# A change to a kernel

A Trainium2 kernel in raw Bass. Each change is traced through the code before it is run; then its result is given, and at the end why.

## The inputs

The reference program's inputs, by name, type and shape:

~~~text
x: float32 [32, 64, 128]
ctx_1024: float32 [32, 64, 128]
fside_BxSx3_0: float32 [32, 64, 3]
L0_attn_gain: float32 []
L0_attn_w_q: float32 [128, 128]
L0_attn_w_k: float32 [128, 128]
L0_attn_w_v: float32 [128, 128]
L0_attn_w_o: float32 [128, 128]
L0_xattn_Wq: float32 [128, 128]
L0_xattn_bq: float32 [128]
L0_xattn_Wk: float32 [128, 128]
L0_xattn_bk: float32 [128]
L0_xattn_Wv: float32 [128, 128]
L0_xattn_bv: float32 [128]
L0_xattn_Wo: float32 [128, 128]
L0_xattn_bo: float32 [128]
L0_ffn_w_gate: int32 [384, 128]
L0_ffn_w_up: int32 [384, 128]
L0_ffn_w_down: int32 [128, 384]
L1_attn_w_q: float32 [128, 128]
L1_attn_s_q: float32 []
L1_attn_b_q: float32 [128]
L1_attn_w_k: float32 [128, 128]
L1_attn_s_k: float32 []
L1_attn_b_k: float32 [128]
L1_attn_w_v: float32 [128, 128]
L1_attn_s_v: float32 []
L1_attn_b_v: float32 [128]
L1_attn_w_o: float32 [128, 128]
L1_attn_s_o: float32 []
L1_attn_b_o: float32 [128]
L1_xattn_Wq: float32 [128, 128]
L1_xattn_bq: float32 [128]
L1_xattn_Wk: float32 [128, 128]
L1_xattn_bk: float32 [128]
L1_xattn_Wv: float32 [128, 128]
L1_xattn_bv: float32 [128]
L1_xattn_Wo: float32 [128, 128]
L1_xattn_bo: float32 [128]
L1_xattn_P: float32 [16, 16]
L1_ffn_w_gate: float32 [384, 128]
L1_ffn_w_up: float32 [384, 128]
L1_ffn_w_down: float32 [128, 384]
L2_attn_w_attn: float32 [128, 384]
L2_attn_w_proj: float32 [128, 128]
L2_xattn_ln_m_g: float32 [128]
L2_xattn_ln_m_b: float32 [128]
L2_xattn_ln_l_g: float32 [128]
L2_xattn_ln_l_b: float32 [128]
L2_xattn_Wq: float32 [128, 1024]
L2_xattn_Wkv: float32 [128, 2048]
L2_xattn_Wout: float32 [1024, 128]
L2_ffn_base_w: float32 [128, 128]
L2_ffn_base_b: float32 [128]
L2_ffn_lora_A: float32 [8, 128, 16]
L2_ffn_lora_B: float32 [8, 16, 128]
L2_ffn_router_w: float32 [8, 128]
L2_ffn_router_b: float32 [8]
L3_attn_Wq: float32 [128, 128]
L3_attn_Wk: float32 [128, 128]
L3_attn_Wv: float32 [128, 128]
L3_attn_conv_q: float32 [128, 4]
L3_attn_conv_k: float32 [128, 4]
L3_attn_conv_v: float32 [128, 4]
L3_attn_Wb: float32 [128, 4]
L3_attn_fir_s: float32 [128, 3]
L3_attn_fir_m: float32 [128, 15]
L3_attn_fir_l: float32 [128, 64]
L3_attn_gW1: float32 [2688, 256]
L3_attn_gb1: float32 [256]
L3_attn_gW2: float32 [256, 20]
L3_attn_gb2: float32 [20]
L3_attn_log_tau: float32 [4]
L3_attn_eps_logit: float32 [4, 5]
L3_attn_norm_w: float32 [32]
L3_attn_Wo: float32 [128, 128]
L3_xattn_Wq: float32 [128, 128]
L3_xattn_bq: float32 [128]
L3_xattn_Wk: float32 [128, 128]
L3_xattn_bk: float32 [128]
L3_xattn_Wv: float32 [128, 128]
L3_xattn_bv: float32 [128]
L3_xattn_Wo: float32 [128, 128]
L3_xattn_bo: float32 [128]
L3_ffn_router_w: float32 [128, 8]
L3_ffn_w1: float32 [8, 128, 128]
L3_ffn_w2: float32 [8, 128, 128]
L3_ffn_shared_gate_up: float32 [128, 256]
L3_ffn_shared_down: float32 [128, 128]
L3_ffn_shared_gate_w: float32 [128, 1]
~~~

## The kernel

This version passes the check below. Parts that the changes do not touch are left out, as marked.

~~~python
from contextlib import ExitStack
import numpy as np
import concourse.bass as bass
from concourse import mybir
ALU = mybir.AluOpType
ACT = mybir.ActivationFunctionType
AX = mybir.AxisListType.X
F32 = mybir.dt.float32
I32 = mybir.dt.int32
P = 128
SEQ = 64
B = 32
NTOK = B * SEQ
NT = NTOK // P
NS = 2
TS = 2
ST = TS * P
SQ = ST // SEQ
NITER = NT // (NS * TS)
H, HD = 16, 8
GR = 4
H2, D2 = 16, 64
KV2 = 2 * SEQ
# ... lines 24 to 27 left out
PERIODS = np.geomspace(0.01, 1.0, 4).astype(np.float32)
INV_FREQ = (2.0 * np.pi / PERIODS).astype(np.float32)
PI_A, PI_B = 6.28125, 0.0019340515136718750
PI_C = float(2 * np.pi - PI_A - PI_B)
def constants():
    i = np.arange(P)[:, None]
    j = np.arange(P)[None, :]
    c = {}
    c["ident"] = (i == j)
    h, f = np.arange(2 * 32)[None, :] // 32, np.arange(2 * 32)[None, :] % 32
    c["key_sums"] = (i // 64 == f // 16) & ((f // HD) % 2 == h)
    c["causal"] = (i % SEQ <= j % SEQ)
    c["within"] = (i % SEQ <= np.arange(SEQ)[None, :])
    i64, j64 = i % 64, np.arange(64)[None, :]
# ... lines 42 to 45 left out
    c["halves"] = ((i // 32) % 2 == np.arange(2)[None, :])
    c["ident32"] = (i % 32 == np.arange(32)[None, :])
    c["head_bias"] = np.where(i // HD == j // HD, 0.0, -1e30)
    c["parity"] = ((i // HD) % 2 == np.arange(2)[None, :])
    c["pair"] = ((i // (2 * HD)) % 2 == np.arange(2)[None, :])
    c["headsel"] = (i // 32 == np.arange(4)[None, :])
    d = np.arange(P) % HD
    rows = np.arange(8)[:, None]
    c["sin_sel"] = np.pad(np.where(rows == d % 4, np.where(d < 4, -1.0, 1.0), 0.0), ((0, P - 8), (0, 0)))
    c["cos_sel"] = np.pad((rows - 4 == d % 4) * 1.0, ((0, P - 8), (0, 0)))
    k = np.arange(156)[None, :]
# ... lines 57 to 62 stand in the diff
    c["half_pi"] = np.full((P, 1), np.pi / 2)
    c["one_row"] = np.ones((P, P))
    return {n: np.ascontiguousarray(a, dtype=np.float32) for n, a in c.items()}
def offsets(widths):
    at, n = {}, 0
    for name, w in widths:
        at[name] = (n, w)
        n += w
    return at, n
CONST_W = [(n, a.shape[1]) for n, a in constants().items()]
A_W = [("L0a_gain", 1)] + [(f"L0x_{n}", w) for n, w in (("Wq", P), ("Wk", P), ("Wv", P), ("Wo", P), ("bq", 1),
# ... lines 74 to 76 left out
      [(f"L1x_{n}", w) for n, w in (("Wq", P), ("Wk", P), ("Wv", P), ("Wo", P), ("bq", 1), ("bk", 1), ("bv", 1),
       ("bo", P), ("P", H))]
# ... lines 79 to 97 left out
    def up(self, name=None):
        self.n += 1
        if name:
            assert name not in self.made, name
            self.made[name] = self.n
        return self.sem, 1
    def at(self, name):
        return self.sem, self.known[self.label, name] if self.known else 1
    def now(self):
        return self.sem, self.n
# ... lines 108 to 113 left out
def bc(ap, axis, n):
    u = ap.unsqueeze(axis)
    shape = list(u.shape)
    shape[axis] = n
    return u.to_broadcast(shape)
# ... lines 119 to 127 left out
def decoder(nc, x, ctx_in, coords, const_d, aw_d, raw_d, intw_d, cw_d, stat_d, fd_d, out, known):
    es = ExitStack()
    with es:
        def sb(name, shape, dt=F32):
            return es.enter_context(nc.sbuf_tensor(name, shape, dt))
        def sem(name):
            return es.enter_context(nc.semaphore(name))
        X = sb("X", [P, NT, P])
        CT = sb("CT", [P, NTOK])
        CN = sb("CN", [P, NTOK])
        ROT = sb("ROT", [P, 2, NTOK])
        XT = ROT[:, 0, :]
        CC = sb("CC", [P, NCONST])
        PA = sb("PA", [P, NFD])
# ... lines 142 to 145 left out
        WC = sb("WC", [P, NCW])
        G1S = sb("G1S", [P, 256])
        AR = sb("AR", [P, NS, ARENA])
        MASKS = sb("MASKS", [P, 24])
        SM = sb("SM", [P, 64])
        PR5 = sb("PR5", [P, 44])
        PS = [es.enter_context(nc.psum_tensor(f"PS{s}", [P, 4, 512], F32)) for s in range(NS)]
        T, A, V, G, S = nc.tensor, nc.scalar, nc.vector, nc.gpsimd, nc.sync
        engine_names = ("pe", "act", "dve", "pool")
        main = Stream([sem(f"{e}_main") for e in engine_names], "main", known)
        streams = [Stream([sem(f"{e}_stream{s}") for e in engine_names], s, known)
                   for s in range(NS)]
        pair = Stream([sem(f"{e}_pair") for e in engine_names], "pair", known)
        SC = sb("SC", [P, NS, 640])
        for s, st in enumerate(streams):
            st.s, st.ps, st.ar = s, PS[s], AR[:, s, :]
            st.x = sb(f"x{s}", [P, TS, P])
            st.xn = sb(f"xn{s}", [P, TS, P])
            st.xb = sb(f"xb{s}", [P, TS, P])
            st.xt = sb(f"xt{s}", [P, ST])
            st.ct = sb(f"ct{s}", [P, ST])
# ... lines 167 to 173 stand in the diff
        small = {}
        o = NAW + 22 * P
        for name, w in (("bn6", 6 * NT), ("mv2", 2 * NT), ("rstd", NT), ("s9", 36), ("r9", 36), ("th", 4 * NT),
                        ("nn", 4 * NT), ("sc8", 8 * NT)):
            small[name] = PA[:, o:o + w]
            o += w
        assert o <= NFD
        bn6, mv2, th, nn, sc8 = (small[n].rearrange("p (t k) -> p t k", t=NT) for n in ("bn6", "mv2", "th", "nn", "sc8"))
        rstd, s9, r9 = (small[n] for n in ("rstd", "s9", "r9"))
        AM = sb("AM", [P, 16])
        SCB = sb("SCB", [P, 16])
        top = sb("top", [1, 1])
        def cc(name):
            o, w = CONST[name]
            return CC[:, o:o + w]
# ... lines 189 to 194 left out
        ident = cc("ident")
# ... lines 196 to 233 left out
        def vector_prologue():
# ... lines 235 to 243 left out
            V.tensor_reduce(s9[:, :], w9, AX, ALU.max, apply_absolute_value=True).then_inc(*v.up())
            V.wait_ge(*v.now())
            V.tensor_scalar(s9[:, :], s9[:, :], float(1 / 7.0), 1e-12, ALU.mult, ALU.max).then_inc(*v.up())
            V.wait_ge(*a.at("l0a.squares"))
            V.tensor_reduce(SM[:, 0:4], sq4, AX, ALU.add).then_inc(*v.up("l0a.sums"))
# ... lines 249 to 253 left out
            V.tensor_scalar(q9, q9, RND, RND, ALU.add, ALU.subtract).then_inc(*v.up())
# ... lines 255 to 269 left out
            for t in range(NT):
                V.tensor_scalar(cnt[:, t, :], ctok[:, t, :], mv2[:, t, 0:1], rstd[:, t:t + 1], ALU.subtract,
# ... lines 272 to 274 left out
            V.tensor_scalar(L0F[:, :, :], iw, float(np.float32(1.0 / 127.0)), None, ALU.mult).then_inc(*v.up())
            V.wait_ge(fs_there, 16)
            for n in range(4):
                V.tensor_scalar(th[:, :, n], fs[:, :, n % 3], float(INV_FREQ[n]), None, ALU.mult).then_inc(*v.up())
            V.wait_ge(*v.now())
            V.tensor_scalar(L0F[:, 6:9, :], L0F[:, 6:9, :], 0.5, None, ALU.mult).then_inc(*v.up())
            V.tensor_scalar(nn[:, :, :], th[:, :, :], float(1 / (2 * np.pi)), RND, ALU.mult, ALU.add).then_inc(*v.up())
            V.wait_ge(*v.now())
            V.tensor_scalar(nn[:, :, :], nn[:, :, :], RND, None, ALU.subtract).then_inc(*v.up())
# ... lines 284 to 292 left out
        def vector_masks(o, w, name, scaled):
            v = main.dve
            for k, (bias, scale, mask) in enumerate((("bq", "sq", "parity"), ("bk", "sk", "pair"))):
                for h in range(2):
                    c, mk = o + 4 * k + 2 * h, cc(mask)[:, h:h + 1]
                    if scaled:
                        V.tensor_tensor(MASKS[:, c:c + 1], mk, w(f"{name}_{scale}"), ALU.mult).then_inc(*v.up())
                    else:
                        V.tensor_copy(MASKS[:, c:c + 1], mk).then_inc(*v.up())
                    V.tensor_tensor(MASKS[:, c + 1:c + 2], mk, w(f"{name}_{bias}"), ALU.mult).then_inc(*v.up())
        def pool_prologue():
            v, g = main.dve, main.pool
            for st in streams:
                G.memset(st.vo[:, :, :, :, :], 0.0).then_inc(*g.up())
                for c in range(2):
# ... lines 308 to 313 stand in the diff
            G.wait_ge(*g.now())
            G.tensor_tensor(rstd[:, :], rstd[:, :], bc(cc("half_neg")[:, 0], 1, NT), ALU.pow).then_inc(*g.up("ctx.rstd"))
            G.wait_ge(*v.at("l0a.sums"))
            G.tensor_scalar(SM[:, 4:8], SM[:, 0:4], 1.0 / P, None, ALU.mult).then_inc(*g.up())
            G.wait_ge(*g.now())
            G.tensor_tensor(SM[:, 8:12], SM[:, 4:8], bc(cc("half_pos")[:, 0], 1, 4), ALU.pow).then_inc(*g.up("l0a.norms"))
        def tensor_prologue():
            p, a, v = main.pe, main.act, main.dve
            T.wait_ge(ctx_there, 16)
            T.wait_ge(cc_there, 16)
            for k in range(4):
                if k >= 2:
                    T.wait_ge(*a.at(f"ctx.columns{k - 2}"))
                for j in range(4):
                    m = T.transpose(PS[k % 2][:, 0, j * P:(j + 1) * P], ctok[:, 4 * k + j, :], ident)
# ... lines 329 to 331 left out
            for w in range(9):
                m = T.transpose(PS[1][:, 1 + w // 4, (w % 4) * P:(w % 4 + 1) * P], q9t[:, w, :], ident)
            m.then_inc(*p.up("l1f.weights_t"))
            T.wait_ge(*v.at("l0a.weights"))
            for w in range(4):
                m = T.transpose(PS[0][:, 1, w * P:(w + 1) * P], sq4[:, w, :], ident)
            m.then_inc(*p.up("l0a.weights_t"))
            T.wait_ge(*v.at("ctx.normed"))
            for k in range(4, 8):
                T.wait_ge(*a.at(f"ctx.columns{k - 2}"))
                for j in range(4):
                    m = T.transpose(PS[k % 2][:, 0, j * P:(j + 1) * P], cnt[:, 4 * (k - 4) + j, :], ident)
                m.then_inc(*p.up(f"ctx.columns{k}"))
            T.wait_ge(stat_there, 16)
            for n in range(20):
                m = T.matmul(PS[0][0:80, 2, 0:256], lhsT=cc("statsel")[:, 76 - 4 * n:156 - 4 * n],
                             rhs=stat[:, 256 * n:256 * n + 256], start=(n == 0), stop=(n == 19))
            m.then_inc(*p.up("gate.sums"))
        def scalar_prologue():
# ... lines 351 to 353 left out
            for k in range(4):
                A.wait_ge(*p.at(f"ctx.columns{k}"))
                A.copy(CT[:, 4 * k * P:4 * (k + 1) * P], PS[k % 2][:, 0, :]).then_inc(*a.up(f"ctx.columns{k}"))
# ... lines 357 to 362 left out
            A.copy(L0A[:, :, :], PS[0][:, 1, :].rearrange("p (w d) -> p w d", d=P)).then_inc(*a.up())
            for k in range(4, 8):
                A.wait_ge(*p.at(f"ctx.columns{k}"))
                A.copy(CN[:, 4 * (k - 4) * P:4 * (k - 3) * P], PS[k % 2][:, 0, :]).then_inc(*a.up(f"ctx.columns{k}"))
# ... lines 367 to 371 left out
            A.activation(sc8[:, :, 4:8], nn[:, :, :], ACT.Sin, scale=-1.0, bias=cc("half_pi")).then_inc(*a.up())
            A.wait_ge(*p.at("gate.sums"))
            A.copy(G1S[0:80, :], PS[0][0:80, 2, 0:256]).then_inc(*a.up())
# ... lines 375 to 379 left out
        def vector_norm(st, k):
# ... lines 381 to 389 left out
            for j in range(TS):
                V.tensor_scalar(st.xn[:, j, :], st.x[:, j, :], st.mv[:, j, 0:1], st.sc[:, 2 + j:3 + j], ALU.subtract,
                                ALU.mult).then_inc(*v.up(f"{k}.xn{j}"))
            yield
        def pool_norm(st, k, factor=1.0, eps=1e-5):
            g = st.pool
            G.wait_ge(*st.dve.at(f"{k}.var1"))
            G.tensor_scalar(st.sc[:, 0:TS], st.mv[:, :, 1], factor, eps, ALU.mult, ALU.add).then_inc(*g.up())
            G.wait_ge(*g.now())
            G.tensor_tensor(st.sc[:, 2:2 + TS], st.sc[:, 0:TS], cc("half_neg")[:, 0:TS], ALU.pow).then_inc(
# ... lines 400 to 402 left out
        def keep_clock(st, bank, first, second):
            for _ in range(second if st.s else first):
                T.matmul(st.ps[:, bank, 0:ST], lhsT=ident, rhs=CC[:, 0:ST], start=True, stop=True)
        def tensor_norm(st, k, early=()):
# ... lines 407 to 412 left out
            for j in range(TS):
                m = T.transpose(st.ps[:, 0, j * P:(j + 1) * P], st.xn[:, j, :], ident)
            m.then_inc(*st.pe.up(f"{k}.xt"))
            yield
        def scalar_norm(st, k, early=()):
# ... lines 418 to 421 left out
            A.copy(st.xt[:, :], st.ps[:, 0, 0:ST]).then_inc(*st.act.up(f"{k}.xt"))
            yield
        def tensor_values(st, k, src, weight, bank):
            w4_ = weight.rearrange("p (r g n) -> p r g n", r=GR, g=2)
            for q in range(SQ):
                for g in range(2):
                    m = T.matmul(st.ps[64 * g:64 * g + 64, bank, q * SEQ:(q + 1) * SEQ],
                                 lhsT=src[:, q * SEQ:(q + 1) * SEQ], rhs=w4_[:, :, g, :], start=True, stop=True)
            m.then_inc(*st.pe.up(f"{k}.values"))
        def scalar_values(st, k, bank):
            A.wait_ge(*st.pe.at(f"{k}.values"))
            for g in range(2):
                rows = slice(64 * g, 64 * g + 64)
# ... lines 435 to 479 stand in the diff
            out_ = st.ps[:, 0, 0:TS * H * (HD + 1)].rearrange("p (j r c h k) -> p j r c h k", j=TS, r=GR, c=2, h=2)
            vo = st.vo[:, :, :, :, :].rearrange("p (q r) c h k -> p q r c h k", q=SQ)
            for h in range(2):
                for q in range(SQ):
                    o = (r * SQ + q) * P + SEQ * h
                    rows = slice(64 * (q % 2), 64 * (q % 2) + 64)
                    m = T.matmul(out_[rows, q // 2, r, :, h, :], lhsT=AT[:, o:o + SEQ], rhs=vo[:, q, r, :, h, :],
# ... lines 487 to 500 stand in the diff
            if eps:
                V.tensor_scalar(rec, sums, eps, None, ALU.add).then_inc(*v.up())
                V.wait_ge(*v.now())
                V.reciprocal(rec, rec).then_inc(*v.up())
            else:
                V.reciprocal(rec, sums).then_inc(*v.up())
            V.wait_ge(*v.now())
            V.tensor_tensor(st.on[:, :, :].rearrange("p j (h d) -> p (j h) d", d=HD), weighed(st)[:, :, 0:HD],
                            bc(rec, 2, HD), ALU.mult).then_inc(*v.up(f"{k}.weighed"))
        def tensor_features(st, k):
            T.wait_ge(*st.dve.at(f"{k}.weighed"))
            for j in range(TS):
                m = T.transpose(st.ps[:, 1, j * P:(j + 1) * P], st.on[:, j, :], ident)
            m.then_inc(*st.pe.up(f"{k}.features"))
        def tensor_project(st, k, weight):
            for j in range(TS):
                m = T.matmul(st.ps[:, 3, j * P:(j + 1) * P], lhsT=st.ot[:, j * P:(j + 1) * P], rhs=weight,
                             start=True, stop=True)
            m.then_inc(*st.pe.up(f"{k}.out"))
        def vector_project(st, k, scale_o, res):
            V.wait_ge(*st.pe.at(f"{k}.out"))
            V.scalar_tensor_tensor(st.x[:, :, :], st.ps[:, 3, 0:ST].rearrange("p (j d) -> p j d", d=P), scale_o, res,
# ... lines 523 to 529 stand in the diff
                m.then_inc(*st.pe.up(f"{k}.keys"))
                tensor_values(st, k, src, w(f"{k}_Wv"), 1)
            own = src is st.xt
            yield from tensor_norm(st, k, early=() if own else (keys,))
            T.wait_ge(*st.act.at(f"{k}.xt"))
            if own:
                keys()
            for n, wn in enumerate(("Wq", "Wqp") if rope else ("Wq",)):
                m = T.matmul(ps[:, 0, n * ST:(n + 1) * ST], lhsT=w(f"{k}_{wn}"), rhs=st.xt[:, :], start=True, stop=True)
            m.then_inc(*st.pe.up(f"{k}.qk"))
# ... lines 540 to 557 stand in the diff
                km = ar[:, 2 * ST:4 * ST].rearrange("p (q h t) -> p q h t", q=SQ, h=2)
                T.wait_ge(*st.act.at(f"{k}.operands" if rope else f"{k}.values1"))
                T.wait_ge(*st.dve.at(f"{k}.operands"))
                for q in range(SQ):
                    for r in range(GR):
                        rows = slice(32 * r, 32 * r + 32)
                        m = T.matmul(ps[:, r, q * P:(q + 1) * P], lhsT=qm[rows, q, :, :], rhs=km[rows, q, :, :],
                                     start=True, stop=True)
# ... lines 566 to 586 stand in the diff
                        A.activation(km[:, :, h, :], ps[:, 2, 0:ST].rearrange("p (q t) -> p q t", q=SQ), ACT.Identity,
                                     scale=MASKS[:, o:o + 1], bias=MASKS[:, o + 1:o + 2]).then_inc(*a.up())
                scalar_values(st, k, 1)
            yield from scalar_norm(st, k, early=() if own else (keys,))
# ... lines 591 to 597 stand in the diff
                    if g % 8 >= 5:
                        A.activation(qp[:, :, g, :], qf.rearrange("p (q t) -> p q t", q=SQ), ACT.Copy,
                                     scale=mix[:, g:g + 1]).then_inc(*a.up(f"{k}.qp{g}"))
            elif rope:
                rq = ar[:, 4 * ST:8 * ST].rearrange("p (c n t) -> p c n t", c=2, n=2)
                qm = ar[:, 0:2 * ST].rearrange("p (q h t) -> p q h t", q=SQ, h=2)
                A.wait_ge(*st.dve.at(f"{k}.rotated"))
                for n, (dst, mask) in enumerate(((qm, "parity"), (km, "pair"))):
# ... lines 606 to 612 stand in the diff
            A.activation(st.ot[:, :], ps[:, 1, 0:ST], ACT.Identity, scale=scale_v, bias=w(f"{k}_bv")).then_inc(
                *a.up(f"{k}.biased"))
            yield
# ... lines 616 to 626 stand in the diff
                for g in range(H):
                    if g % 8 < 5:
                        V.tensor_scalar(qp[:, :, g, :], qf.rearrange("p (q t) -> p q t", q=SQ), mix[:, g:g + 1], None,
                                        ALU.mult).then_inc(*v.up(f"{k}.qp{g}"))
            else:
                qm = ar[:, 0:2 * ST].rearrange("p (q h t) -> p q h t", q=SQ, h=2)
                km = ar[:, 2 * ST:4 * ST].rearrange("p (q h t) -> p q h t", q=SQ, h=2)
                if rope is not None:
                    rq = ar[:, 4 * ST:8 * ST].rearrange("p (c n t) -> p c n t", c=2, n=2)
                    for c, biases in enumerate((("bq", "bk"), ("bqp", "bkp"))):
                        for n, bias in enumerate(biases):
                            V.scalar_tensor_tensor(rq[:, c, n, :], ps[:, 2 * n, c * ST:(c + 1) * ST], w(f"{k}_{bias}"),
# ... lines 639 to 641 left out
                        *v.up(f"{k}.rotated"))
                    V.wait_ge(*v.now())
                    for n, (dst, mask) in enumerate(((qm, "parity"), (km, "pair"))):
                        V.tensor_scalar(dst[:, :, 0, :], rq[:, 0, n, :].rearrange("p (q t) -> p q t", q=SQ),
                                        cc(mask)[:, 0:1], None, ALU.mult).then_inc(*v.up(f"{k}.operands" if n else None))
                else:
                    for h in range(2):
                        o = masks + 2 * h
                        V.tensor_scalar(qm[:, :, h, :], ps[:, 0, 0:ST].rearrange("p (q t) -> p q t", q=SQ),
# ... lines 651 to 657 stand in the diff
            yield
            V.wait_ge(*st.pool.at(f"{k}.xb"))
            vector_project(st, k, scale_o, st.xb[:, :, :])
            yield
        def pool_attention(st, k, w):
            yield from pool_norm(st, k)
            G.wait_ge(*st.dve.at(f"{k}.xn1"))
            G.tensor_tensor(st.xb[:, :, :], st.x[:, :, :], bc(w(f"{k}_bo"), 1, TS), ALU.add).then_inc(
                *st.pool.up(f"{k}.xb"))
            for _ in range(5):
                yield
        def tensor_l0_attention(st):
            k, ps, ar = "L0a", st.ps, st.ar
            w = L0A[:, :, :].rearrange("p w d -> p (w d)")
            qf = ar[:, 0:512].rearrange("p (j n) -> p j n", j=TS)
# ... lines 673 to 684 left out
            for q in range(SQ):
                rows = slice(SEQ * (q % 2), SEQ * (q % 2) + SEQ)
                m = T.matmul(ps[:, q % 2, (q // 2) * P:(q // 2 + 1) * P], lhsT=qf[rows, q // 2, 0:P],
                             rhs=qf[rows, q // 2, P:2 * P], start=True, stop=True)
            m.then_inc(*st.pe.up(f"{k}.scores"))
# ... lines 690 to 704 left out
        def scalar_l0_attention(st):
# ... lines 706 to 712 left out
            A.copy(ar[:, 1024:1024 + ST], ps[:, 2, 0:ST]).then_inc(*a.up())
            yield
            yield
            A.wait_ge(*st.dve.at(f"{k}.below"))
            A.activation(g4, g4, ACT.Exp, scale=0.125).then_inc(*a.up(f"{k}.exps"))
            yield
            A.wait_ge(*st.pe.at(f"{k}.mixed"))
            A.copy(ar[:, 2048:2560], ps[:, 3, :]).then_inc(*a.up(f"{k}.mixed"))
# ... lines 721 to 735 left out
        def vector_l0_attention(st):
# ... lines 737 to 742 left out
            mx = st.sc[:, 128:132].rearrange("p (a b) -> p a b", a=2)
# ... lines 744 to 746 left out
            V.tensor_reduce(ss, sq, AX, ALU.add).then_inc(*v.up())
# ... lines 748 to 751 left out
            V.tensor_scalar(ss, ss, float(1 / np.sqrt(HD)), 1e-4, ALU.mult, ALU.add).then_inc(*v.up())
# ... lines 753 to 755 left out
            V.tensor_tensor(qk, pq, bc(ss, 3, HD), ALU.mult).then_inc(*v.up(f"{k}.qk"))
            yield
            V.wait_ge(*st.pe.at(f"{k}.scores"))
            V.tensor_tensor(g4, ps[:, 0:2, 0:2 * P].rearrange("p a (b n) -> p a b n", b=2),
                            bc(bc(cc("head_bias"), 1, 2), 1, 2), ALU.add).then_inc(*v.up())
            V.wait_ge(*v.now())
            V.tensor_reduce(mx, g4, AX, ALU.max).then_inc(*v.up())
            V.wait_ge(*v.now())
            V.tensor_tensor(g4, g4, bc(mx, 3, P), ALU.subtract).then_inc(*v.up(f"{k}.below"))
            yield
            V.wait_ge(*st.act.at(f"{k}.exps"))
            V.tensor_reduce(mx, g4, AX, ALU.add).then_inc(*v.up())
            V.wait_ge(*v.now())
            V.reciprocal(mx, mx).then_inc(*v.up())
            V.wait_ge(*v.now())
            V.tensor_tensor(g4, g4, bc(mx, 3, P), ALU.mult).then_inc(*v.up(f"{k}.shares"))
# ... lines 772 to 800 left out
        def scalar_l0_ffn(st):
# ... lines 802 to 805 left out
            A.activation(st.ar[:, 0:3 * ST], gate, ACT.Tanh, scale=0.5).then_inc(*st.act.up(f"{k}.tanh"))
# ... lines 807 to 836 left out
        def scalar_part_a(st, i):
            cols = bass.ds(i * (NS * ST) + st.s * ST, ST)
            A.copy(st.ct[:, :], CT[:, cols]).then_inc(*st.act.up())
# ... lines 840 to 847 left out
            A.copy(XT[:, cols], st.xt[:, :]).then_inc(*st.act.up("L1f.kept"))
            yield
        def vector_part_a(st, i):
# ... lines 851 to 862 left out
            V.wait_ge(*st.act.at("L1f.kept"))
            V.tensor_reduce(st.sc[:, 4:5], st.xt[:, :], AX, ALU.max, apply_absolute_value=True).then_inc(*v.up())
# ... lines 865 to 901 left out
        def scalar_cross_weights(name, first):
# ... lines 903 to 905 left out
            for b in range(2):
                for g in range(2):
                    A.copy(heads[:, b, g, :, :], bank[3 + 2 * g + b].rearrange("p (c d) -> p c d", d=P)).then_inc(
                        *main.act.up(f"{name}.kept" if b and g else None))
        def tensor_scale(name, col, after=None):
            p, v = main.pe, main.dve
            if after:
                T.wait_ge(*v.at(f"{after}.scale"))
            T.wait_ge(*v.at(f"{name}.most"))
            T.transpose(bank[7][0:1, 0:P], col, ident).then_inc(*p.up(f"{name}.row"))
            T.wait_ge(*v.at(f"{name}.top"))
            T.matmul(bank[7][:, P:P + 1], lhsT=cc("one_row")[0:1, :], rhs=top[:, :], start=True, stop=True).then_inc(
                *p.up(f"{name}.top"))
        def vector_scale(name, dst, factor=None):
            p, v = main.pe, main.dve
            V.wait_ge(*p.at(f"{name}.row"))
            V.tensor_reduce(top[:, :], bank[7][0:1, 0:P], AX, ALU.max).then_inc(*v.up(f"{name}.top"))
# ... lines 923 to 932 left out
            V.reciprocal(SCB[:, dst + 1:dst + 2], SCB[:, dst:dst + 1]).then_inc(*v.up(f"{name}.scale"))
        def tensor_l1_ffn():
# ... lines 935 to 945 left out
            tensor_scale("up", AM[:, 9:10])
            tensor_scale("gate", AM[:, 10:11], after="up")
            for n in range(4):
# ... lines 949 to 955 left out
                for c, sel in enumerate(("cos_sel", "sin_sel")):
                    T.matmul(bank[2 + 2 * (n % 2) + c], lhsT=cc(sel)[0:8, :], rhs=rot8, start=True, stop=True).then_inc(
# ... lines 958 to 962 left out
            T.wait_ge(*a.at("cross.scores.kept"))
            tensor_cross_weights("cross.out", 2, 3)
            tensor_scale("product", AM[:, 9:10])
            T.wait_ge(*a.at("cross.out.kept"))
# ... lines 967 to 974 left out
        def scalar_l1_ffn():
            p, a, v = main.pe, main.act, main.dve
            for c in range(NC):
                for n in range(6):
                    e = 6 * c + n
                    A.wait_ge(*p.at(f"hidden{e}"))
                    A.copy((U if n < 3 else Gt)[:, n % 3, c * CH:(c + 1) * CH], bank[e % 8]).then_inc(*a.up(f"hidden{e}"))
            A.wait_ge(*v.at("gate.scale"))
            for c in range(2):
                A.activation(chunk(U, c), chunk(U, c), ACT.Identity, scale=SCB[:, 3:4], bias=cc("round")).then_inc(
                    *a.up(f"up{c}"))
            for c in range(NC):
# ... lines 987 to 989 left out
                A.activation(TH[c % 2], chunk(Gt, c), ACT.Tanh, scale=0.5).then_inc(*a.up(f"tanh{c}"))
                if c + 2 < NC:
                    A.activation(chunk(U, c + 2), chunk(U, c + 2), ACT.Identity, scale=SCB[:, 3:4],
                                 bias=cc("round")).then_inc(*a.up(f"up{c + 2}"))
                A.wait_ge(*p.at(f"angles{c}"))
                A.copy(XQ[c % 2][0:8, :], bank[c % 2][0:8, :]).then_inc(*a.up(f"angles{c}"))
                for n in range(2):
                    A.wait_ge(*p.at(f"rotation{c}{n}"))
                    A.copy(ROT[:, n, 512 * c:512 * c + 512], bank[2 + 2 * (c % 2) + n]).then_inc(*a.up(f"rotation{c}{n}"))
            scalar_cross_weights("cross.scores", 0)
            A.wait_ge(*v.at("gated.scale"))
            for c in range(NC):
                A.activation(chunk(Gt, c), chunk(Gt, c), ACT.Identity, scale=SCB[:, 7:8], bias=cc("round")).then_inc(
# ... lines 1003 to 1005 left out
            for c in range(NC):
                A.activation(chunk(Gt, c), chunk(Gt, c), ACT.Identity, scale=SCB[:, 10:11], bias=cc("round")).then_inc(
# ... lines 1008 to 1010 left out
        def vector_l1_ffn():
            p, a, v = main.pe, main.act, main.dve
            V.tensor_tensor(AM[:, 0:1], SM[:, 0:1], SM[:, 1:2], ALU.max).then_inc(*v.up("x.most"))
            vector_scale("x", 0)
            for c in range(NC + 1):
                if c < NC:
# ... lines 1017 to 1022 left out
                    V.tensor_scalar(xq, xq, RND, SCB[:, 0:1], ALU.subtract, ALU.mult).then_inc(*v.up(f"x.rounded{c}"))
# ... lines 1024 to 1029 left out
            V.tensor_reduce(AM[:, 9:11], AM[:, 1:9].rearrange("p (a b) -> p a b", a=2), AX, ALU.max).then_inc(
# ... lines 1031 to 1034 left out
            for c in range(NC):
# ... lines 1036 to 1039 left out
                V.tensor_scalar(g, g, RND, SCB[:, 4:5], ALU.subtract, ALU.mult).then_inc(*v.up(f"gate{c}"))
                V.wait_ge(*a.at(f"up{c}"))
                V.tensor_scalar(chunk(U, c), chunk(U, c), RND, None, ALU.subtract).then_inc(*v.up())
# ... lines 1043 to 1045 left out
                V.tensor_scalar(th_, th_, RND, 65535.0, ALU.subtract, ALU.min).then_inc(*v.up())
# ... lines 1047 to 1051 left out
            V.tensor_reduce(AM[:, 9:10], AM[:, 1:5], AX, ALU.max).then_inc(*v.up("gated.most"))
            vector_scale("gated", 6)
            V.tensor_tensor(SCB[:, 12:13], SCB[:, 6:7], SCB[:, 2:3], ALU.mult).then_inc(*v.up())
            for c in range(NC):
                u, g = chunk(U, c), chunk(Gt, c)
                V.wait_ge(*a.at(f"gated{c}"))
                V.scalar_tensor_tensor(g, g, RND, u, ALU.subtract, ALU.mult).then_inc(*v.up())
# ... lines 1059 to 1061 left out
            V.tensor_reduce(AM[:, 9:10], AM[:, 1:5], AX, ALU.max).then_inc(*v.up("product.most"))
# ... lines 1063 to 1068 left out
            for c in range(NC):
                g, xs = chunk(Gt, c), X[:, 4 * c:4 * c + 4, :]
                V.wait_ge(*a.at(f"product{c}"))
                V.tensor_scalar(g, g, RND, None, ALU.subtract).then_inc(*v.up(f"product{c}"))
# ... lines 1073 to 1077 left out
        def scalar_prepare_c():
            a = main.act
            A.wait_ge(wc_there, 16)
            A.activation(PR5[:, 4:24], wc("L3a_eps"), ACT.Tanh, scale=0.5).then_inc(*a.up("paths.tanh"))
            A.activation(SM[:, 0:4], wc("L3a_tau"), ACT.Abs).then_inc(*a.up())
            A.wait_ge(*a.now())
            A.activation(SM[:, 0:4], SM[:, 0:4], ACT.Exp, scale=-1.0).then_inc(*a.up())
            A.wait_ge(*a.now())
            A.activation(SM[:, 0:4], SM[:, 0:4], ACT.Ln, bias=1.0).then_inc(*a.up("paths.log"))
        def vector_prepare_c():
# ... lines 1088 to 1093 left out
            V.tensor_reduce(PR5[:, 28:32], PR5[:, 4:24].rearrange("p (h c) -> p h c", c=5), AX, ALU.add).then_inc(*v.up())
# ... lines 1095 to 1104 left out
        def pool_prepare_c():
            G.wait_ge(wc_there, 16)
            for n in range(3):
                w4c = wc("L3a_cw")[:, 4 * n * P:4 * (n + 1) * P].rearrange("p (k c) -> p k c", k=4)
                G.tensor_tensor(w4c, w4c, bc(wc("L3a_w")[:, n * P:(n + 1) * P], 1, 4), ALU.mult).then_inc(*main.pool.up())
# ... lines 1110 to 1117 left out
        def tensor_l2_attention(st):
# ... lines 1119 to 1131 left out
            for q in range(SQ):
                for r in range(GR):
# ... lines 1134 to 1136 left out
                    if q == SQ - 1:
                        m.then_inc(*st.pe.up(f"{k}.scores{r}"))
            yield
            T.wait_ge(*st.act.at(f"{k}.values1"))
            T.wait_ge(*st.dve.at(f"{k}.masked0"))
            for r in range(GR):
                T.wait_ge(*st.dve.at(f"{k}.masked{r}"))
# ... lines 1144 to 1150 left out
        def scalar_l2_attention(st):
# ... lines 1152 to 1157 left out
            A.activation(lo, lo, ACT.Exp).then_inc(*a.up(f"{k}.exps"))
            A.wait_ge(*st.dve.at(f"{k}.features"))
            for h in range(2):
                A.activation(dst[:, 1, :, h, :], f[:, ST:2 * ST].rearrange("p (q t) -> p q t", q=SQ), ACT.Copy,
                             scale=cc("pair")[:, h:h + 1]).then_inc(*a.up(f"{k}.keys" if h else None))
# ... lines 1163 to 1165 left out
            A.copy(st.ot[:, :], st.ps[:, 1, 0:ST]).then_inc(*a.up(f"{k}.features"))
            yield
            yield
        def vector_l2_attention(st):
# ... lines 1170 to 1172 left out
            AT = ar[:, 6144:8192]
# ... lines 1174 to 1176 left out
            V.wait_ge(*st.act.at(f"{k}.exps"))
            V.scalar_tensor_tensor(f, ps[:, 0, :], 0.0, lo, ALU.max, ALU.add).then_inc(*v.up(f"{k}.features"))
            V.wait_ge(*v.now())
            for h in range(2):
                V.tensor_scalar(dst[:, 0, :, h, :], f[:, 0:ST].rearrange("p (q t) -> p q t", q=SQ),
                                cc("parity")[:, h:h + 1], None, ALU.mult).then_inc(*v.up(f"{k}.queries" if h else None))
            yield
            for r in range(GR):
                V.wait_ge(*st.pe.at(f"{k}.scores{r}"))
                V.tensor_tensor(AT[:, 512 * r:512 * r + 512].rearrange("p (n k) -> p n k", k=P),
                                ps[:, r, :].rearrange("p (q k) -> p q k", k=P), bc(cc("causal"), 1, SQ),
                                ALU.mult).then_inc(*v.up(f"{k}.masked{r}"))
# ... lines 1189 to 1216 left out
        def tensor_cross():
            G2, O2 = (cross_w[:, m:m + 2, :, :].rearrange("p m c d -> p (m c) d") for m in (0, 2))
            for n in range(len(JOBS) + LAG["out"]):
# ... lines 1220 to 1228 left out
                for st, j in at_lag(n, LAG["scores"]):
# ... lines 1230 to 1236 left out
                    m.then_inc(*st.pe.up(f"{d.name}.scores"))
# ... lines 1238 to 1242 left out
                for st, j in at_lag(n, LAG["weigh"]):
                    d = Cross(st, j)
                    T.wait_ge(*st.dve.at("L2x.tokens"))
                    T.wait_ge(*st.act.at(f"{d.name}.turned"))
# ... lines 1247 to 1250 left out
                for st, j in at_lag(n, LAG["turn"]):
# ... lines 1252 to 1255 left out
                    m.then_inc(*st.pe.up(f"{d.name}.turned"))
# ... lines 1257 to 1266 left out
        def scalar_cross():
            for n in range(len(JOBS) + LAG["weigh"]):
# ... lines 1269 to 1273 left out
                for st, j in at_lag(n, LAG["weigh"]):
                    d = Cross(st, j)
                    A.wait_ge(*st.pe.at(f"{d.name}.weighed"))
                    A.copy(d.weighed, d.sums.rearrange("p q g t -> p g q t")).then_inc(*st.act.up(f"{d.name}.weighed"))
                for st, j in at_lag(n, LAG["turn"]):
                    d = Cross(st, j)
                    A.wait_ge(*st.pe.at(f"{d.name}.turned"))
                    A.copy(d.buf, d.bank).then_inc(*st.act.up(f"{d.name}.turned"))
                for st, j in at_lag(n, LAG["scores"] + 1):
                    d = Cross(st, j)
                    A.wait_ge(*st.dve.at(f"{d.name}.below"))
                    A.activation(d.buf, d.buf, ACT.Exp, scale=D2 ** -0.5).then_inc(*st.act.up(f"{d.name}.exps"))
        def vector_cross():
            for n in range(len(JOBS) + LAG["out"]):
                for st, j in at_lag(n, LAG["scores"]):
                    d, v = Cross(st, j), st.dve
                    V.wait_ge(*st.pe.at(f"{d.name}.scores"))
                    scores = d.bank.rearrange("p (n k) -> p n k", k=P)
                    V.tensor_reduce(d.most, scores, AX, ALU.max).then_inc(*v.up())
                    V.wait_ge(*v.now())
                    V.tensor_tensor(d.blocks, scores, bc(d.most, 2, P), ALU.subtract).then_inc(*v.up(f"{d.name}.below"))
# ... lines 1295 to 1298 left out
                for st, j in at_lag(n, LAG["scores"] + 1):
                    d, v = Cross(st, j), st.dve
                    V.wait_ge(*st.act.at(f"{d.name}.exps"))
                    V.tensor_reduce(d.total, d.blocks, AX, ALU.add).then_inc(*v.up())
# ... lines 1303 to 1317 left out
        def scalar_l2_cross(st):
            yield
            A.wait_ge(*st.pe.at("L2x.xt"))
            A.activation(st.kvt[:, :, SEQ:KV2], st.ps[:, 0, 0:ST].rearrange("p (q t) -> p q t", q=SQ), ACT.Identity,
                         scale=wc("L2x_lg"), bias=wc("L2x_lb")).then_inc(*st.act.up("L2x.latents"))
# ... lines 1323 to 1334 left out
        def vector_ranks(v, lg, gt, cnt, ties=None):
# ... lines 1336 to 1341 left out
                V.tensor_tensor(ties, ties, bc(cc("before").rearrange("p (e j) -> p e j", e=NE), 1, TS),
                                ALU.mult).then_inc(*v.up())
# ... lines 1344 to 1346 left out
            V.tensor_reduce(cnt, gt, AX, ALU.add).then_inc(*v.up())
# ... lines 1348 to 1372 left out
        def scalar_l2_ffn(st):
# ... lines 1374 to 1376 left out
            A.wait_ge(*st.dve.at(f"{k}.below"))
            A.activation(lg, lg, ACT.Exp).then_inc(*st.act.up(f"{k}.exps"))
            yield
            A.wait_ge(*st.pe.at(f"{k}.shares_t"))
            A.copy(st.ar[:, ST:2 * ST], st.ps[:, 0, 0:ST]).then_inc(*st.act.up(f"{k}.shares_t"))
            yield
            yield
        def vector_l2_ffn(st):
# ... lines 1385 to 1389 left out
            mx = sc[:, 4:6]
# ... lines 1391 to 1395 left out
            V.tensor_reduce(mx, lg, AX, ALU.max).then_inc(*v.up())
            V.wait_ge(*v.now())
            V.tensor_tensor(lg, lg, bc(mx, 2, NE), ALU.subtract).then_inc(*v.up(f"{k}.below"))
# ... lines 1399 to 1401 left out
            V.wait_ge(*st.act.at(f"{k}.exps"))
            V.tensor_tensor(lg, lg, cnt, ALU.mult).then_inc(*v.up())
            V.wait_ge(*v.now())
            V.tensor_reduce(mx, lg, AX, ALU.add).then_inc(*v.up())
            V.wait_ge(*v.now())
            V.reciprocal(mx, mx).then_inc(*v.up())
            V.wait_ge(*v.now())
            V.tensor_scalar(mx, mx, 2.0, None, ALU.mult).then_inc(*v.up())
            V.wait_ge(*v.now())
            V.tensor_tensor(lg, lg, bc(mx, 2, NE), ALU.mult).then_inc(*v.up())
# ... lines 1412 to 1422 left out
        def pool_l2_ffn(st):
            k = "L2f"
            yield from pool_norm(st, k)
            G.wait_ge(*st.dve.at(f"{k}.xn1"))
            G.tensor_tensor(st.xb[:, :, :], st.x[:, :, :], bc(wc("L2f_bb"), 1, TS), ALU.add).then_inc(
# ... lines 1428 to 1470 left out
        def tensor_l3_attention(st):
# ... lines 1472 to 1609 left out
            for j in range(TS):
                T.wait_ge(*v.at(f"{k}.parts{j}"))
# ... lines 1612 to 1629 left out
        def scalar_l3_attention(st):
# ... lines 1631 to 1634 left out
            A.copy(d.xtp[:, :, 3:SEQ + 3], ps[:, 0, 0:ST].rearrange("p (q t) -> p q t", q=SQ)).then_inc(*a.up(f"{k}.xt"))
            A.wait_ge(*a.now())
            A.copy(st.xt[:, :].rearrange("p (q t) -> p q t", q=SQ), d.xtp[:, :, 3:SEQ + 3]).then_inc(
# ... lines 1638 to 1640 left out
            A.activation(d.th[:, 0:512], ps[:, 0, :], ACT.Tanh, scale=0.5).then_inc(*a.up(f"{k}.tanh_qk"))
# ... lines 1642 to 1644 left out
            A.activation(d.beta.rearrange("p h j -> p j h"), ps[:, 2, 0:8].rearrange("p (j h) -> p j h", h=4), ACT.Tanh,
                         scale=0.5).then_inc(*a.up(f"{k}.beta"))
# ... lines 1647 to 1654 left out
            A.activation(d.paths[:, :, 3, :], ps[:, 3, 0:ST].rearrange("p (j n) -> p j n", j=TS), ACT.Copy,
                         scale=0.5).then_inc(*a.up(f"{k}.path_v"))
# ... lines 1657 to 1694 left out
            for c in range(2):
                A.activation(d.hg[:, c * ST:(c + 1) * ST], ps[:, 1 + c, 0:ST], ACT.Gelu,
                             bias=wc("L3a_gb1")[:, c:c + 1]).then_inc(*a.up(f"{k}.gelu" if c else None))
# ... lines 1698 to 1710 left out
        def vector_l3_attention(st):
# ... lines 1712 to 1735 left out
            def both_shares():
                lh = SC[:, :, 64:104].rearrange("p s (n c) -> p s n c", c=5)
                mx = SC[:, :, 104:112]
# ... lines 1739 to 1750 left out
            def both_rms():
                for u in streams:
                    V.wait_ge(*u.dve.at(f"{k}.mixed_squares"))
                mx = SC[:, :, 104:112]
# ... lines 1755 to 1853 left out
            mx = sc[:, 104:112].rearrange("p (j h) -> p j h", j=TS)
# ... lines 1855 to 1943 left out
        def vector_l3_ffn(st):
# ... lines 1945 to 1951 left out
            mx, sg = sc[:, 4:6], sc[:, 40:42]
# ... lines 1953 to 2049 left out
def kernel(**inputs):
# ... lines 2051 to 2060 left out
    def pack(table, widths):
        parts = [table[n] for n, _ in widths]
        for p_, (n, w) in zip(parts, widths):
            assert p_.shape == (P, w), (n, p_.shape, w)
        return np.ascontiguousarray(np.concatenate(parts, axis=1))
# ... lines 2066 to 2127 left out
~~~

## The check

Each version is built for the chip and then run in the instruction-level simulator with its race detector on. The run must end, and the outputs must be finite and agree with the reference within bounds. A version can fail by a data race, a semaphore race, a deadlock, NaN or inf, wrong values, a read of memory that it has not written, or a refusal by the build. The simulator fills memory that was never written with NaN and refuses most reads of bytes that still belong to an earlier tile. The race detector takes semaphore waits and drains, with what follows from them, as order. Queue order serves between TensorE's matmuls and transposes, except in the row-tile case below; on another engine it does not order a compute instruction's write after an earlier compute instruction's read, whatever the distance. It also counts as data races, when nothing orders them, two engines on one PSUM bank and 32-partition quadrant, reads included; two matmuls from different row tiles of one tiling mode into one bank and quadrant; and two Pool instructions in which different Q7 cores both read or both write the same 16 partitions, the cores being counted from each operand's start partition. A wait on an engine's compute instruction covers its earlier compute instructions. Most reads of SBUF or PSUM bytes last written under another tensor's name are refused, padding included.

## Change 1, to the kernel above

~~~diff
--- before.py
+++ after.py
@@ -57,6 +57,8 @@
     c["statsel"] = np.where(k - 76 == i // 32, np.where(i // 32 < 3, 1.0 / 32, 1.0), 0.0)
     e = np.arange(NE)
     c["before"] = np.broadcast_to((e[None, :] < e[:, None]).reshape(1, NE * NE), (P, NE * NE))
+    block = np.arange(4 * P)[None, :] // 64
+    c["lesser"] = -1.0 * ((i % 32 < 8) & (i % 32 == block))
     c["half_neg"] = np.full((P, 8), -0.5)
     c["half_pos"] = np.full((P, 1), 0.5)
     c["round"] = np.full((P, 1), RND)
@@ -167,7 +169,7 @@
             st.kvt = sb(f"kvt{s}", [P, SQ, KV2])
             st.ot = sb(f"ot{s}", [P, ST])
             st.vo = sb(f"vo{s}", [P, SQ * GR, 2, 2, HD + 1])
-            st.on = sb(f"on{s}", [P, TS, P])
+            st.on = st.xn
             st.bn = sb(f"bn{s}", [P, TS, 6])
             st.mv = sb(f"mv{s}", [P, TS, 2])
             st.sc = SC[:, s, :]
@@ -308,6 +310,7 @@
                     G.wait_ge(*g.now())
                     G.memset(st.vo[64 * c:64 * c + 64, :, c, :, HD], 1.0).then_inc(*g.up())
                 G.wait_ge(*g.now())
+            G.memset(SC[:, :, 480:608], 0.0).then_inc(*g.up())
             G.wait_ge(cc_there, 16)
             G.wait_ge(*v.at("ctx.var"))
             G.tensor_scalar(rstd[:, :], mv2[:, :, 1], 1e-5, None, ALU.add).then_inc(*g.up())
@@ -435,45 +438,70 @@
                 A.copy(st.vo[rows, :, g, :, 0:HD],
                        st.ps[rows, bank, 0:SQ * SEQ].rearrange("p (n h d) -> p n h d", h=2, d=HD)).then_inc(
                     *st.act.up(f"{k}.values{g}"))
-        def vector_softmax(st, k, width, E):
-            v = st.dve
+        def most(st, r):
+            return st.sc[:, 480 + 32 * r:480 + 32 * r + 8]
+        def attention_parts(st):
+            return st.ar[:, 4096:4096 + P], st.ar[:, 6144:8192]
+        def vector_softmax(st, k):
             for r in range(GR):
-                n = 512 // width
-                sc3 = st.ps[:, r, :].rearrange("p (a k) -> p a k", k=width)
-                er = E[:, 512 * r:512 * r + 512]
-                mx = st.sc[:, 64 + 8 * r:64 + 8 * r + n]
                 V.wait_ge(*st.pe.at(f"{k}.scores{r}"))
-                V.tensor_reduce(mx, sc3, AX, ALU.max).then_inc(*v.up())
-                V.wait_ge(*v.now())
-                V.tensor_tensor(er.rearrange("p (a k) -> p a k", k=width), sc3, bc(mx, 2, width),
-                                ALU.subtract).then_inc(*v.up(f"{k}.below{r}"))
-        def scalar_softmax(st, k, parts, scale):
-            def kept(u, r):
+                V.tensor_reduce(most(st, r), st.ps[:, r, :].rearrange("p (a k) -> p a k", k=SEQ), AX, ALU.max).then_inc(
+                    *st.dve.up(f"{k}.most{r}"))
+        def scalar_softmax(st, k, scale):
+            def kept(u):
+                A.wait_ge(*u.pe.at(f"{k}.most_t"))
+                A.copy(attention_parts(u)[0], u.ps[:, 3, 0:P]).then_inc(*u.act.up(f"{k}.most_t"))
+            def exps(u, r):
                 A.wait_ge(*u.pe.at(f"{k}.turned{r}"))
-                A.copy(parts(u)[1][:, 512 * r:512 * r + 512], u.ps[:, r, :]).then_inc(*u.act.up(f"{k}.turned{r}"))
-            E = parts(st)[0]
-            for r in range(GR):
-                er = E[:, 512 * r:512 * r + 512]
-                A.wait_ge(*st.dve.at(f"{k}.below{r}"))
-                A.activation(er, er, ACT.Exp, scale=scale).then_inc(*st.act.up(f"{k}.exps{r}"))
-                if r:
-                    kept(st, r - 1)
-                elif st.s:
-                    kept(streams[0], GR - 1)
+                A.activation(attention_parts(u)[1][:, 512 * r:512 * r + 512], u.ps[:, r, :], ACT.Exp,
+                             scale=scale).then_inc(*u.act.up(f"{k}.exps{r}"))
+            kept(st)
             if st.s:
-                kept(st, GR - 1)
-        def tensor_softmax(st, k, parts, weigh, lag):
-            E = parts(st)[0]
-            for r in range(GR):
-                T.wait_ge(*st.act.at(f"{k}.exps{r}"))
-                for n in range(4):
-                    m = T.transpose(st.ps[:, r, n * P:(n + 1) * P], E[:, (4 * r + n) * P:(4 * r + n + 1) * P], ident)
-                m.then_inc(*st.pe.up(f"{k}.turned{r}"))
-                if st.s or r >= lag:
-                    weigh(st if r >= lag else streams[0], (r - lag) % GR)
+                exps(streams[0], 2)
+                exps(streams[0], 3)
+            exps(st, 0)
+            exps(st, 1)
             if st.s:
-                for r in range(GR - lag, GR):
-                    weigh(st, r)
+                exps(st, 2)
+                exps(st, 3)
+        def tensor_softmax(st, k, turned_scores):
+            def scores(u):
+                for r in range(3):
+                    T.wait_ge(*u.dve.at(f"{k}.most{r}"))
+                for n in range(SQ):
+                    for r in range(3):
+                        turned_scores(u, r, n)
+                T.wait_ge(*u.dve.at(f"{k}.most3"))
+                T.matmul(u.ps[:, 3, 0:P], lhsT=u.sc[:, 480:608], rhs=ident, start=True, stop=True).then_inc(
+                    *u.pe.up(f"{k}.most_t"))
+            def less(u, r, n):
+                rows = slice(32 * r, 32 * r + 32)
+                m = T.matmul(u.ps[:, r, n * P:(n + 1) * P], lhsT=cc("lesser")[rows, n * P:(n + 1) * P],
+                             rhs=attention_parts(u)[0][rows, :], start=False, stop=(n == SQ - 1))
+                if n == SQ - 1:
+                    m.then_inc(*u.pe.up(f"{k}.turned{r}"))
+            def less_most(u):
+                T.wait_ge(*u.act.at(f"{k}.most_t"))
+                for n in range(SQ):
+                    turned_scores(u, 3, n)
+                    for r in range(3):
+                        less(u, r, n)
+                for n in range(SQ):
+                    less(u, 3, n)
+            def weigh(u, *quarters):
+                for r in quarters:
+                    T.wait_ge(*u.act.at(f"{k}.values1"))
+                    T.wait_ge(*u.act.at(f"{k}.exps{r}"))
+                    tensor_weigh(u, k, attention_parts(u)[1], r)
+            scores(st)
+            if st.s:
+                weigh(streams[0], 0)
+            less_most(st)
+            if st.s:
+                weigh(streams[0], 1, 2, 3)
+                weigh(st, 0, 1)
+                tensor_features(streams[0], k)
+                weigh(st, 2, 3)
         def weighed(st):
             return st.ps[:, 0, 0:TS * H * (HD + 1)].rearrange("p (n k) -> p n k", k=HD + 1)
         def tensor_weigh(st, k, AT, r):
@@ -487,14 +515,6 @@
                                  start=True, stop=True)
             if r == GR - 1:
                 m.then_inc(*st.pe.up(f"{k}.weighed"))
-        def attention_parts(st):
-            return st.ar[:, 4096:6144], st.ar[:, 6144:8192]
-        def tensor_attention_weigh(k):
-            def weigh(st, r):
-                T.wait_ge(*st.act.at(f"{k}.values1"))
-                T.wait_ge(*st.act.at(f"{k}.turned{r}"))
-                tensor_weigh(st, k, attention_parts(st)[1], r)
-            return weigh
         def vector_weigh(st, k, eps):
             v, rec, sums = st.dve, st.sc[:, 96:96 + TS * H], weighed(st)[:, :, HD]
             V.wait_ge(*st.pe.at(f"{k}.weighed"))
@@ -523,7 +543,20 @@
                                    ALU.mult, ALU.add).then_inc(*st.dve.up(f"{k}.x"))
         def tensor_attention(st, k, w, src, mix=False, rope=False):
             ps, ar = st.ps, st.ar
-            E, AT = ar[:, 4096:6144], ar[:, 6144:8192]
+            def masked(u):
+                return (u.ar[:, o:o + 2 * ST].rearrange("p (q h t) -> p q h t", q=SQ, h=2) for o in (0, 2 * ST))
+            def turned_scores(u, r, q):
+                rows = slice(32 * r, 32 * r + 32)
+                qm, km = masked(u)
+                T.matmul(u.ps[:, r, q * P:(q + 1) * P], lhsT=km[rows, q, :, :], rhs=qm[rows, q, :, :],
+                         start=(q == 0), stop=False)
+            def turned_mixed(u, r, q):
+                qp = u.ar[:, 0:16 * ST].rearrange("p (q g t) -> p q g t", q=SQ, g=H)
+                kf = u.ar[:, 4352 + q * SEQ:4352 + (q + 1) * SEQ]
+                for g in range(2):
+                    h = 4 * r + 2 * g
+                    T.matmul(u.ps[64 * g:64 * g + 64, r, q * P:(q + 1) * P], lhsT=kf, rhs=qp[:, q, h:h + 2, :],
+                             start=(q == 0), stop=False)
             def keys():
                 for n, wn in enumerate(("Wk", "Wkp") if rope else ("Wk",)):
                     m = T.matmul(ps[:, 2, n * ST:(n + 1) * ST], lhsT=w(f"{k}_{wn}"), rhs=src[:, :], start=True, stop=True)
@@ -540,18 +573,17 @@
             yield
             if mix:
                 qp = ar[:, 0:16 * ST].rearrange("p (q g t) -> p q g t", q=SQ, g=H)
-                kf = AT[:, ST:2 * ST]
+                kf = ar[:, 4352:4352 + ST]
                 T.wait_ge(*st.act.at(f"{k}.values1"))
                 for r in range(GR):
                     T.wait_ge(*st.dve.at(f"{k}.qp{(3, 4, 11, 12)[r]}"))
                     if r in (1, 3):
                         T.wait_ge(*st.act.at(f"{k}.qp{(0, 7, 0, 15)[r]}"))
                     for q in range(SQ):
-                        for g in (2 * r, 2 * r + 1):
-                            o = q * P + (g % 2) * SEQ
-                            for h in range(2):
-                                m = T.matmul(ps[64 * h:64 * h + 64, r, o:o + SEQ], lhsT=qp[:, q, 2 * g + h, :],
-                                             rhs=kf[:, q * SEQ:(q + 1) * SEQ], start=True, stop=True)
+                        for g in range(2):
+                            o, h = q * P + g * SEQ, 4 * r + 2 * g
+                            m = T.matmul(ps[:, r, o:o + SEQ], lhsT=qp[:, q, h:h + 2, :],
+                                         rhs=kf[:, q * SEQ:(q + 1) * SEQ], start=True, stop=True)
                     m.then_inc(*st.pe.up(f"{k}.scores{r}"))
             else:
                 qm = ar[:, 0:2 * ST].rearrange("p (q h t) -> p q h t", q=SQ, h=2)
@@ -566,21 +598,24 @@
                         if q == SQ - 1:
                             m.then_inc(*st.pe.up(f"{k}.scores{r}"))
             yield
-            tensor_softmax(st, k, attention_parts, tensor_attention_weigh(k), 1)
-            yield
-            tensor_features(st, k)
-            yield
-            T.wait_ge(*st.act.at(f"{k}.biased"))
-            tensor_project(st, k, w(f"{k}_Wo"))
+            tensor_softmax(st, k, turned_mixed if mix else turned_scores)
+            yield
+            if st.s:
+                T.wait_ge(*streams[0].act.at(f"{k}.biased"))
+                tensor_project(streams[0], k, w(f"{k}_Wo"))
+                tensor_features(st, k)
+            yield
+            if st.s:
+                T.wait_ge(*st.act.at(f"{k}.biased"))
+                tensor_project(st, k, w(f"{k}_Wo"))
             yield
         def scalar_attention(st, k, w, masks=None, mix=None, rope=False, scale_v=1.0, own=False):
             ps, ar, a = st.ps, st.ar, st.act
-            E, AT = ar[:, 4096:6144], ar[:, 6144:8192]
             km = ar[:, 2 * ST:4 * ST].rearrange("p (q h t) -> p q h t", q=SQ, h=2)
             def keys():
                 A.wait_ge(*st.pe.at(f"{k}.keys"))
                 if mix is not None:
-                    A.activation(AT[:, ST:2 * ST], ps[:, 2, 0:ST], ACT.Identity, bias=w(f"{k}_bk")).then_inc(*a.up())
+                    A.activation(ar[:, 4352:4352 + ST], ps[:, 2, 0:ST], ACT.Identity, bias=w(f"{k}_bk")).then_inc(*a.up())
                 elif not rope:
                     for h in range(2):
                         o = masks + 4 + 2 * h
@@ -591,7 +626,7 @@
             if own:
                 keys()
             if mix is not None:
-                qf = AT[:, 0:ST]
+                qf = ar[:, 4608:4608 + ST]
                 qp = ar[:, 0:16 * ST].rearrange("p (q g t) -> p q g t", q=SQ, g=H)
                 A.wait_ge(*st.dve.at(f"{k}.qf"))
                 for g in range(H):
@@ -606,7 +641,7 @@
                     A.activation(dst[:, :, 1, :], rq[:, 0, n, :].rearrange("p (q t) -> p q t", q=SQ), ACT.Copy,
                                  scale=cc(mask)[:, 1:2]).then_inc(*a.up(f"{k}.operands" if n else None))
             yield
-            scalar_softmax(st, k, attention_parts, float(1 / np.sqrt(np.float32(HD))))
+            scalar_softmax(st, k, float(1 / np.sqrt(np.float32(HD))))
             yield
             yield
             A.wait_ge(*st.pe.at(f"{k}.features"))
@@ -616,11 +651,10 @@
             yield
         def vector_attention(st, k, w, masks=None, mix=None, rope=None, scale_o=1.0):
             ps, ar, v = st.ps, st.ar, st.dve
-            E, AT = ar[:, 4096:6144], ar[:, 6144:8192]
             yield from vector_norm(st, k)
             V.wait_ge(*st.pe.at(f"{k}.qk"))
             if mix is not None:
-                qf = AT[:, 0:ST]
+                qf = ar[:, 4608:4608 + ST]
                 qp = ar[:, 0:16 * ST].rearrange("p (q g t) -> p q g t", q=SQ, g=H)
                 V.tensor_scalar(qf, ps[:, 0, 0:ST], w(f"{k}_bq"), None, ALU.add).then_inc(*v.up(f"{k}.qf"))
                 V.wait_ge(*v.now())
@@ -651,7 +685,7 @@
                                         MASKS[:, o:o + 1], MASKS[:, o + 1:o + 2], ALU.mult, ALU.add).then_inc(
                             *v.up(f"{k}.operands" if h else None))
             yield
-            vector_softmax(st, k, SEQ, E)
+            vector_softmax(st, k)
             yield
             vector_weigh(st, k, None)
             yield
~~~

### Trace

**Step 1. The diff in order.**
- Constants: `lesser`, [128, 512], enters CC.
- `st.on = st.xn`: one buffer dropped per stream.
- Pool prologue: memset of `SC[:, :, 480:608]`.
- Softmax helpers rewritten: maxima go to `sc[480+32r : +8]`, are turned into bank 3 and copied to `ar[4096:4224]`. Transposed scores accumulate in banks 0..3, and Exp goes PSUM to `ar[6144:8192]`.
- The old `attention_parts` and `tensor_attention_weigh` go.
- `turned_scores` and `turned_mixed` are new. In the mix case, kf moves to ar 4352:4608 and qf to 4608:4864, and M of the first scores becomes 128.
- Stream 0's features and projection move into stream 1's steps.

**Step 2. `lesser` and space.** `block` is column//64, 0..7; the table holds -1 where i%32 < 8 equals the block. CC grows by 512 × 4 = 2048 bytes per partition. Dropping `on0` and `on1` frees 2 × 2 × 128 × 4 = 2048. The net is zero.

**Step 3. Does `st.on = st.xn` overwrite live data?** `xn` is read by the transposes before `{k}.xt`. `on` is written after `V.wait_ge(*st.pe.at(f"{k}.weighed"))`, a later PE instruction, so that wait covers the transposes. The next norm writes `xn` after `vector_project` waited for `{k}.out`, which follows the features transposes on PE. The Pool add reads `st.x`, not `xn`. L0a, L2 and L3 uses are partly left out; nothing printed keeps `xn` alive past its transposes.

**Step 4. Padding of the maxima.** The most_t matmul reads all 128 columns of `sc[480:608]`, while DVE writes only 8 of each 32. A NaN there would survive multiplication by zero in `less`. The memset fills every column for both streams. Is it ordered before DVE's first write? Pool signals it, then `G.wait_ge(*g.now())` and `ctx.rstd` follow; DVE uses `rstd` in the `cnt` loop, its wait standing in left-out lines. PE follows DVE through `{k}.most{r}`. All Pool operands involved have ordinary partition mapping here, the memset starting at partition 0 after a wait. Later writers of these columns are not printed; finite values there would be multiplied by zero.

**Step 5. The algebra.** SQ = 4, so each bank has 8 blocks of 64 columns. In the masked case, partitions are (query head, t) and block a = 2q + key half. Matmul with ident gives row 32r+a, column (h, t). For n = 0, r = 0, `less` uses rows 0:32 and table columns 0:128: partition m gets minus row m//64. For n = 3, r = 3, rows 96:128 with columns 384:512 give rows 6 and 7. This is minus the maximum of block 2n + m//64, for the right query column. `turned_scores` swaps qm and km, giving partition (key half, key), column (query half, t), the layout the old transpose produced for `tensor_weigh`.

In the mix case, head 4r+2g with two heads on 128 partitions gives block 2q+g. The transposed matmul places it at partitions 64g, columns (head, t). The layouts agree. Operands qp[:, q, h:h+2, :] are two adjacent runs of 64, contiguous as 128, M = 128, legal.

**Step 6. Written bits.** `start=(q == 0)` clears the whole bank on the written quadrants. At q = 1, 2, 3 the columns have clear bits, so they overwrite and set. `less` then adds with `start=False`. In mix, g = 0 clears quadrants 0 and 1, g = 1 clears 2 and 3; the Trainium skill gives the zero region per bank and quadrant, so the second start leaves the first's sums countable. The last flag does not matter to these bits.

**Step 7. Row tiles and queue order.** Masked `turned_scores(u, r)` and `less(u, r)` both use rows 32r into bank r, one row tile. In mix, the full 128-row `turned_mixed` precedes 32-row `less`. For r = 0..2, the wait for the ACT copy of most_t, a later PE instruction, covers them. For r = 3 no wait stands between; the modes differ, so the stated race on different row tiles of one mode does not apply, and queue order serves. Most_t into bank 3 follows `most3`, which follows the first scores.

**Step 8. Bank collisions.** `scores` waits for most0..2 before writing banks 0..2; DVE may then be in bank 3 only. PE writes bank 3 after most3. ACT reads bank 3, and PE rewrites it after `T.wait_ge(*u.act.at(f"{k}.most_t"))`. Each Exp waits `turned{r}`, signalled at n = 3 of `less`. `weigh(u, 0)` writes bank 0 after exps0; later quarters also write bank 0, while ACT is in banks 2 or 3. Features write bank 1 after DVE's `weighed`, which follows all four Exps through PE. The projection to bank 3 waits for `biased`. No overlap is left.

**Step 9. Can the three queues deadlock?** ACT: kept s0, exps s0 0 and 1, kept s1, exps s0 2 and 3, exps s1 0..3, biased s0, biased s1. PE: scores s0, less_most s0, scores s1, weigh s0 0, less_most s1, weigh s0 1..3, weigh s1 0..1, features s0, weigh s1 2..3, project s0, features s1, project s1. DVE: maxima s0, maxima s1, weigh s0, weigh s1, project s0, project s1. Kept s1 needs most_t s1, issued before weigh s0 0. Features s0 needs DVE weigh s0, which needs only weigh s0 3. Features s1 needs DVE weigh s1, ahead of project s0. No cycle appears. The yield count is unchanged, three after the scores.

**Step 10. Arena bytes.** In mix, qp takes 0:4096, most_t 4096:4224, kf 4352:4608, qf 4608:4864, AT 6144:8192: disjoint, and qp and kf survive for the second pass. The qp waits cover heads 4r..4r+3 as before. The next kept copy waits for a later most_t, covering earlier PE reads of `ar[4096:4224]`; AT rewrites wait for `turned`, later than earlier weighs. The early write of kf at 4352 waits for `{k}.keys` on PE; whether the preceding layer still has other readers there stands in left-out lines.

**Step 11. Leftovers.** Printed uses of E and AT as local names were all replaced; `attention_parts` returns a 128-column first part. Names such as `most0` and `most_t` are unique per layer label. Waits on `below{r}` go with their increments. Whether a left-out caller uses the old helper signatures cannot be seen.

**Step 12. Weighing.** No printed fault survives. The riskiest new access is the read of all of `sc[480:608]` by most_t, closed by `G.memset(SC[:, :, 480:608], 0.0)`. Next comes the accumulation across quarters, closed by `start=(q == 0)`. Residual doubt sits in unseen users of `xn`, `on` and the moved kf bytes. The forecast is a pass.

Verdict before the run: it passes the check (chance of passing: 82 in 100).

### Result

The version passed the check.

## Why change 1 passed

A near version produced NaN or inf:

~~~text
NonfiniteError: dt.float32@PS0_set:[[2048, 128], [1, 512]]_acted has 191 nonfinite elements, 0.29144287109375%
~~~

From that version to this one:

~~~diff
--- before.py
+++ after.py
@@ -553,5 +553,5 @@
             def turned_mixed(u, r, q):
                 qp = u.ar[:, 0:16 * ST].rearrange("p (q g t) -> p q g t", q=SQ, g=H)
-                kf = u.ar[:, 6144 + ST + q * SEQ:6144 + ST + (q + 1) * SEQ]
+                kf = u.ar[:, 4352 + q * SEQ:4352 + (q + 1) * SEQ]
                 for g in range(2):
                     h = 4 * r + 2 * g
~~~

The scores are now formed twice: once to take the maxima, once turned so that Exp can read them straight from PSUM. Exp stays bounded only if both passes multiply the same operands. The first `mix` pass uses `kf = ar[:, 4352:4352 + ST]`, the bytes that `keys()` writes. The second must read them too, and `kf = u.ar[:, 4352 + q * SEQ:4352 + (q + 1) * SEQ]` does: for q = 0 to 3 it covers 4352:4608.

The near version differs only there. It read from `6144 + ST`, so 6400:6656, inside the Exp output range 6144:8192, which `keys()` no longer writes. The turned scores then came from other contents, while `less` still subtracted the maxima of the true ones.

Differences well above zero overflow Exp. That is the likely reading of the message: the name shows an activation over [128, 512] of PS0, one bank, and 191 of 65,536 elements is the printed 0.29144 per cent. The message gives neither the layer nor the values read.

The rule comes from the code: a maximum bounds Exp only for the scores that it was taken from.

On a chip. No chip run of this version is shown, and a pass in the simulator leaves that open.

The trace in hindsight. Step 10 decided it, with step 5: it lists kf at 4352:4608 apart from qp, the most_t copy and AT, and has kf survive for the second pass. It does not quote the read in `turned_mixed` beside the write in `keys()`, the pair that the near version broke, and step 12 ranks the padding memset as riskiest instead. Step 11 is too wide where it says that all printed uses of AT as a local name were replaced, since `vector_l2_attention` keeps its own `AT = ar[:, 6144:8192]`, without harm. Recounted: SQ = 4, qp 16 × 256 = 4096 columns, space +2048 and −2048 bytes.

Steps 3, 4, 10 and 11 leaned on left-out lines for users of `xn`, the wait before `cnt`, earlier readers of kf's bytes and callers. Step 9 assumed the unprinted order of stream 0 before stream 1. The pass settles these doubts for the checker.

To carry over. When a softmax takes its maxima from one computation of the scores and applies Exp to a second, check that both read each operand from the same address range, and that its writer and every reader moved together.
